# A change to a kernel

A Trainium2 kernel in raw Bass. Each change is traced through the code before it is run; then its result is given, and at the end why.

## The inputs

From the reference program:

~~~python
kernel_name = 'mk_cond_seq_d4_seqx_r4_2cd273'
~~~

The reference program's inputs, by name, type and shape:

~~~text
x: float32 [4, 512, 256]
cond_256: float32 [4, 64]
L0_cond_weight: float32 [256]
L0_cond_bias: float32 [256]
L0_cond_lin_w: float32 [256, 64]
L0_cond_lin_b: float32 [256]
L1_cond_Wd: float32 [128, 256]
L1_cond_bd: float32 [128]
L1_cond_Wu: float32 [256, 128]
L1_cond_bu: float32 [256]
L1_cond_Wdd: float32 [32768, 64]
L1_cond_bdd: float32 [32768]
L1_cond_Wdu: float32 [32768, 64]
L1_cond_bdu: float32 [32768]
L2_cond_norm_w: float32 [256, 64]
L2_cond_up_w: float32 [2048, 256]
L2_cond_down_w: float32 [256, 1024]
L3_cond_attn_gamma_w: float32 [256, 64]
L3_cond_attn_beta_w: float32 [256, 64]
L3_cond_W_q: float32 [256, 256]
L3_cond_W_k: float32 [256, 256]
L3_cond_W_v: float32 [256, 256]
L3_cond_W_o: float32 [256, 256]
L3_cond_attn_alpha_w: float32 [256, 64]
L3_cond_ffn_gamma_w: float32 [256, 64]
L3_cond_ffn_beta_w: float32 [256, 64]
L3_cond_gate_w: float32 [1024, 256]
L3_cond_hidden_w: float32 [1024, 256]
L3_cond_out_w: float32 [256, 1024]
L3_cond_out_b: float32 [256]
L3_cond_ffn_alpha_w: float32 [256, 64]
~~~

## The kernel

This version passes the check below. Parts that the changes do not touch are left out, as marked.

~~~python
from contextlib import ExitStack
import concourse.bass as bass
from concourse import mybir
F32 = mybir.dt.float32
F32R = mybir.dt.float32r
BF16 = mybir.dt.bfloat16
ACT = mybir.ActivationFunctionType
ALU = mybir.AluOpType
AX = mybir.AxisListType
B, L, D = 4, 512, 256
P = 128
C = D // P
T = L // P
CND = 64
BN = 128
FF = 1024
FT = FF // P
HID = 1024
HT = HID // P
NH, DH = 16, 16
G = 4
NG = NH // G
VW = DH + 1
SCALE = 0.25
MAGIC = 12582912.0
HYP_SCALE = 0.1
KROWS = 3 * 32
SROWS = KROWS + 2
V_W, V_BIAS, V_LINB, V_BD, V_BU = 0, 2, 4, 6, 7
Q_B0, Q_S2, Q_GA, Q_BA, Q_GF, Q_BF = 0, 2, 4, 6, 8, 10
NQ = 12
HP = 8
SLOT = 2
HALF = L // 2
QK_BANK = (2, 3, 7, 4)
TURN_MAX = (9, 6, 6)
TURN_HEADS = 12
RING = 3
LEAD = 3
def build(nc, x, cond_t, cond_blk, vec_w, alpha_w, vecs, out_b, hyp_base, hyp_bias, hyp_w,
          up_w, down_w, qk_w, vo_w, gh_w, out_w, out):
    ctx = ExitStack()
    with ctx:
        def sb(name, shape, dt=F32):
            return ctx.enter_context(nc.sbuf_tensor(name, shape, dt))
        def sem(name):
            return ctx.enter_context(nc.semaphore(name))
# ... lines 48 to 53 left out
        hypw = sb("hypw", [P, B, 2 * D])
        alphaw = sb("alphaw", [CND, 2 * D])
        ident = sb("ident", [P, P])
        ident16 = sb("ident16", [P, P], BF16)
        vec = sb("vec", [P, 9])
        w_sq = sb("w_sq", [P, C])
        prm_all = sb("prm_all", [P, B, NQ])
        prm = sb("prm", [P, NQ])
        condT = sb("condT", [CND, B])
        cond_bc = sb("cond_bc", [CND, P])
        hblk = sb("hblk", [P, 32])
        alpha = sb("alpha", [P, 2 * D])
        alpha_ob = sb("alpha_ob", [P, D])
        outb = sb("outb", [P, D])
# ... lines 68 to 90 left out
        def keys_of(g):
            return kst[(g + 2) % 3]
        def cut(first_col, columns, **dims):
            v = arena[:, first_col:first_col + columns]
            if not dims:
                return v
            names = " ".join(dims)
            first = list(dims)[:-1]
            return v.rearrange(f"p ({names}) -> p {names}", **{k: dims[k] for k in first})
# ... lines 100 to 109 left out
        x_tok = cut(4096, 1024, t=T, d=D)
# ... lines 111 to 115 left out
        xn3 = cut(0, 1024, t=T, d=D)
        xn4 = cut(8192, 1024, t=T, d=D)
        oS = cut(8192, 1024, r=2, n=L)
        qT8 = cut(8192, 1024).bitcast(BF16).rearrange("p (r f n) -> p r f n", r=2, f=FT)
        oT = cut(6144, 1024, c=C, n=L)
        tmpz = cut(0, 1024, t=T, d=D)
        piece = cut(0, 4096, r=2, g=4, n=512)
        vecw_in = arena[0:CND, 4096:4096 + 6 * D]
        down_in = hypw[:, :, :].rearrange("p b n -> p (b n)")
        bias_in = vow[:, 0, :]
        hy = cut(6144, 2048, h=2, s=2, n=512)
        stage = cut(8192, 1024, r=2, n=512)
        ones = alpha_ob[:, 0:P]
        base = alpha
        hyp_out = nc.dram_tensor("hyp_out", (2, 8, HP * 4 * 512), F32, kind="Internal").ap()
        psum = ctx.enter_context(nc.psum_tensor("psum", [P, 8, 512], F32))
        bank = [psum[:, i, :] for i in range(8)]
        first_dn = bank[6]
        small_in, hblk_in, vow_in, stage_in, down_sem, piece_in, hyp_moved, x_in = (
            [sem("small_in"), sem("hblk_in"), sem("vow_in"), [sem("stage_in0"), sem("stage_in1")], sem("down_in_s"),
             [sem(f"piece_in{i}") for i in range(3)], sem("hyp_moved"), sem("x_in")])
        hyp_stored = [sem("hyp_stored0"), sem("hyp_stored1")]
        keys_free = sem("keys_free")
        queries_in = [sem(f"queries_in{i}") for i in range(3)]
        keys_in = [sem(f"keys_in{i}") for i in range(3)]
        hblk_set = sem("hblk_set")
        act_zero, keys_ones = sem("act_zero"), sem("keys_ones")
        rows_in, out_done = sem("rows_in"), sem("out_done")
        pool_ready = sem("pool_ready")
        d_held, d_whi = sem("dve_held"), sem("dve_whi")
        chain = sem("dve_chain")
        pchain = sem("pool_chain")
        e_half = sem("pe_half")
        (e_prm, e_hyp, e_wsum, e_alpha, e_l0T, e_down, e_up, e_x2tok, e_vg, e_qT, e_y, e_n1T, e_qk, e_v,
         e_max, e_maxT, e_score, e_pvk, e_oT, e_onT, e_wo, e_n2T, e_gh, e_out) = [
            sem("pe_" + n) for n in ("prm hyp wsum alpha l0T down up x2tok vg qT y n1T qk v max maxT score "
                                     "pvk oT onT wo n2T gh out").split()]
        (a_tanh, a_hyp, a_whi, a_sd0, a_x1, a_dn, a_h2, a_x2tok, a_ss2, a_sd2, a_gelu, a_round, a_qT, a_ss3,
         a_sd3, a_h3, a_qk, a_v, a_mrow, a_p, a_o, a_onT, a_ss4, a_sd4, a_h4, a_silu) = [
            sem("act_" + n) for n in ("tanh hyp whi sd0 x1 dn h2 x2tok ss2 sd2 gelu round qT ss3 sd3 h3 qk v "
                                      "mrow p o onT ss4 sd4 h4 silu").split()]
        (d_const, d_wabs, d_downq, d_wlo, d_prm, d_base, d_hyp, d_batch, d_mv, d_xn, d_x1, d_dn, d_x2, d_h2,
# ... lines 158 to 166 left out
                    splits.append((src[:, c, n:n + 512], dst[0][:, c, n:n + 512], dst[1][:, c, n:n + 512]))
        for f in range(0, HT, 2):
            splits.append(tuple(w[:, f:f + 2, :] for w in (out_w, *outw)))
        NU = NG * G * T
        FIRST_MAX = G * T + LEAD
        def max_tiles(g, k):
            return min(NU, FIRST_MAX + 3 * (G * T * g + k + 1) // 2)
        NSPLIT = len(splits)
        NPIECE = 2 * HP
        FETCH_AT = NSPLIT // 2 + 1
        AT_PARAMS, AT_WSUM, AT_TURN, AT_DOWN = 1, 6, 4, 12
        SMALL = 7
        block = ctx.enter_context(nc.Block())
        @block.sync
        def _(sp):
            def load_piece(n):
                m, s = n // HP, n % HP
                if n >= 2:
                    sp.wait_ge(e_hyp, n - 1)
                sp.dma_start(piece[:, n % 2, :, :], hyp_w[m].rearrange("p (g s n) -> p g s n", g=4, s=HP)[:, :, s, :]
                             ).then_inc(piece_in[n % 2], 16)
            sp.dma_start(hblk[:, 0:8], cond_blk).then_inc(hblk_in, 16)
            load_piece(0)
            sp.dma_start(condT[:, :], cond_t).then_inc(small_in, 16)
            sp.dma_start(vec[:, :], vecs).then_inc(small_in, 16)
            sp.dma_start(vecw_in, vec_w).then_inc(small_in, 16)
            load_piece(1)
            sp.dma_start(down_in, down_w).then_inc(down_sem, 16)
            sp.dma_start(alpha[:, :], hyp_base).then_inc(small_in, 16)
            sp.dma_start(bias_in, hyp_bias).then_inc(small_in, 16)
            sp.dma_start(alphaw[:, :], alpha_w).then_inc(small_in, 16)
            sp.dma_start(outb[:, :], out_b.partition_broadcast(P)).then_inc(small_in, 16)
            sp.wait_ge(e_prm, 1)
            sp.dma_start(x_tok[:, :, :], x[0:L, :].rearrange("(t p) d -> p t d", p=P)).then_inc(x_in, 16)
            for n in range(2, NPIECE):
                load_piece(n)
                if n == 4:
                    sp.wait_ge(d_base, 1)
                    sp.dma_start(vow[:, :, :], vo_w).then_inc(vow_in, 16)
            def stack_q(b, g):
                if g >= 3:
                    sp.wait_ge(e_score, b * (NG * T * G) + T * G * (g - 2))
                if g == 2:
                    sp.wait_ge(act_zero, b + 1)
                for k, part in enumerate((0, 1, 0)):
                    for e in range(2):
                        src = split[32 * g + DH * e:32 * g + DH * e + DH, 4 * part:4 * part + 2, :]
                        dst = qst[g % 3][32 * k + DH * e:32 * k + DH * e + DH, e::2, :]
                        sp.dma_start(dst.bitcast(F32), src.bitcast(F32)).then_inc(queries_in[g % 3], 16)
            def maxima_rows(b, g):
                sp.wait_ge(a_mrow, b * NG + g + 1)
                sp.wait_ge(d_mrow, b * NG + g + 1)
                for k in range(2):
                    dst = qst[g % 3][KROWS + k:KROWS + k + 1, :, :].rearrange("p i (t n) -> p (i t) n", t=T)
                    sp.dma_start(dst.bitcast(F32), mrow[k][:, :].bitcast(F32)).then_inc(rows_in, 16)
            def batch(b, last):
                if not last:
                    sp.wait_ge(d_x3, b * T + T)
                    sp.dma_start(x_tok[:, :, :], x[bass.ds(b * L + L, L), :].rearrange("(t p) d -> p t d", p=P)
                                 ).then_inc(x_in, 16)
                sp.wait_ge(a_qk, b * 4 + 2)
                sp.wait_ge(d_qk, b * 4 + 2)
                for g in range(3):
                    stack_q(b, g)
                maxima_rows(b, 0)
                maxima_rows(b, 1)
                stack_q(b, 3)
                maxima_rows(b, 2)
                maxima_rows(b, 3)
                sp.wait_ge(d_outs, b * 2 + 2)
                sp.dma_start(out[bass.ds(b * L, L), :].rearrange("(t p) d -> p t d", p=P), x4_tok[:, :, :]
                             ).then_inc(out_done, 16)
            with sp.Fori(0, B - 1) as b:
                batch(b, False)
            batch(B - 1, True)
            sp.wait_ge(out_done, 16 * B + 16)
        POOL_READY = 6
        @block.gpsimd
        def _(pool):
            pool.memset(hblk[:, 8:32], 0.0).then_inc(hblk_set, 1)
            pool.memset(ident[:, :], 0.0).then_inc(pchain, 1)
            pool.memset(ident16[:, :], 0.0).then_inc(pchain, 1)
            pool.wait_ge(pchain, 2)
            for m in (ident, ident16):
                pool.affine_select(out=m[:, :], in_=m[:, :], compare_op=ALU.not_equal, fill=1.0, base=0,
                                   pattern=[[-1, P]], channel_multiplier=1).then_inc(pool_ready, 1)
            for i in range(2):
                pool.memset(qst[i][:, :, :].bitcast(F32), 0.0).then_inc(pool_ready, 1)
            pool.memset(kst[2][:, :, :].bitcast(F32), 1.0).then_inc(pool_ready, 1)
            pool.memset(vals[:, :, :, :], 1.0).then_inc(pool_ready, 1)
            def stack_k(b, g):
                if g >= 3:
                    pool.wait_ge(keys_ones, b * 2 + 2)
                    pool.wait_ge(e_score, b * (NG * T * G) + T * G * (g - 2))
                    pool.sem_inc(keys_free, 1)
                for k, part in enumerate((0, 0, 1)):
                    src = split[32 * g:32 * g + 32, 4 * part + 2:4 * part + 4, :]
                    pool.dma_start(keys_of(g)[32 * k:32 * k + 32, :, :].bitcast(F32), src.bitcast(F32)
                                   ).then_inc(keys_in[g % 3], 16)
            def load_stage(n):
                if n >= 2:
                    pool.wait_ge(d_wlo, n - 1)
                src = splits[n][0]
                dst = stage[:, n % 2, :]
                if len(src.shape) == 3:
                    dst = dst.rearrange("p (a b) -> p a b", b=src.shape[2])
                pool.dma_start(dst, src).then_inc(stage_in[n % 2], 16)
            def fetch(m):
                for hf in range(2):
                    pool.wait_ge(hyp_stored[hf], 16 * 4 * (m + 1) * HP // SLOT // 2)
                if m == 0:
                    pool.wait_ge(d_downq, 1)
                    for r in range(C):
                        pool.dma_start(hypw[:, :, r * BN:(r + 1) * BN],
                                       hyp_out[0, 4 * r:4 * r + 4, :].rearrange("b (p n) -> p b n", p=P)
                                       ).then_inc(hyp_moved, 16)
                else:
                    for r in range(2):
                        pool.dma_start(hypw[CND * r:CND * r + CND, :, D:2 * D],
                                       hyp_out[1, 4 * r:4 * r + 4, :].rearrange("b (p n) -> p b n", p=CND)
                                       ).then_inc(hyp_moved, 16)
            for n in range(NSPLIT):
                load_stage(n)
                if n == FETCH_AT:
                    fetch(0)
            fetch(1)
            pool.wait_ge(pool_ready, POOL_READY)
            with pool.Fori(0, B) as b:
                pool.wait_ge(e_vg, b * 8 + 1)
                pool.sem_inc(keys_free, 1)
                pool.memset(qst[2][:, :, :].bitcast(F32), 0.0).then_inc(act_zero, 1)
                pool.wait_ge(act_zero, b + 1)
                pool.wait_ge(a_qk, b * 4 + 4)
                pool.wait_ge(d_qk, b * 4 + 4)
                pool.sem_inc(keys_free, 1)
                stack_k(b, 0)
                stack_k(b, 1)
                for i in range(2):
                    pool.memset(kst[i][KROWS:SROWS, :, :].bitcast(F32), 1.0).then_inc(keys_ones, 1)
                stack_k(b, 2)
                stack_k(b, 3)
        @block.scalar
        def _(s):
            def tanh():
                s.wait_ge(e_prm, 1)
                for c in range(C):
                    s.activation(prm_all[:, :, Q_B0 + c], bank[0][:, 4 * c:4 * c + 4], ACT.Tanh,
                                 bias=vec[:, V_LINB + c:V_LINB + c + 1]).then_inc(a_tanh, 1)
            def store(h):
                m, k = h * SLOT // HP, h * SLOT % HP
                s.wait_ge(a_hyp, SLOT * (h + 1))
                for g in range(4):
                    col = (g * HP + k) * 512
                    s.dma_start(hyp_out[m, :, col:col + SLOT * 512],
                                hy[32 * g:32 * g + 8, h % 2, :, :].rearrange("p s n -> p (s n)")
                                ).then_inc(hyp_stored[h % 2], 16)
            def hyp(n):
                s.wait_ge(e_hyp, n + 1)
                h = n // SLOT
                if h >= 2:
                    s.wait_ge(hyp_stored[h % 2], 16 * 4 * (h // 2))
                s.activation(hy[:, h % 2, n % SLOT, :], bank[1 + n % 2], ACT.Copy,
                             scale=HYP_SCALE).then_inc(a_hyp, 1)
                if n % SLOT == SLOT - 1:
                    store(h)
            def weights(n):
                s.wait_ge(stage_in[n % 2], 16 * (n // 2 + 1))
                src = stage[:, n % 2, :]
                dst = splits[n][1]
                if len(dst.shape) == 3:
                    src = src.rearrange("p (a b) -> p a b", b=dst.shape[2])
                s.activation(dst, src, ACT.Copy).then_inc(a_whi, 1)
            def affine(b, done, src, cols, col_s, col_b, hi, signal, full=fT):
                for k in range(2):
                    for c in range(C):
# ... lines 342 to 345 left out
                        s.activation(to, src(c), ACT.Identity, scale=scale,
                                     bias=prm[:, col_b + c:col_b + c + 1]).then_inc(signal, 1)
            def half_affine(b, h, done, bank_no, col_s, col_b, hi, signal):
                s.wait_ge(done, b * 2 + h + 1)
                affine(b, None, lambda c: bank[bank_no][:, HALF * c:HALF * c + HALF],
                       slice(HALF * h, HALF * h + HALF), col_s, col_b, hi, signal)
            def square(tiles, src, spare, ss, signal):
                for t in tiles:
                    s.activation(spare[:, t, :], src[:, t, :], ACT.Square,
                                 accum_out=stat[:, ss, t:t + 1]).then_inc(signal, 1)
            def root(tiles, ss, sd, rooted):
                s.activation(stat[:, sd, tiles], stat[:, ss, tiles], ACT.Sqrt, scale=1.0 / D,
                             bias=eps6).then_inc(rooted, 1)
            def deviation(f):
                s.wait_ge(d_mv, f + 1)
                s.activation(stat[:, SD0, :], mv[:, :, 1], ACT.Sqrt, bias=eps5).then_inc(a_sd0, 1)
            def front_x1(f, full=fT):
                s.wait_ge(d_batch, f + 1)
                affine(f, e_l0T, lambda c: bank[4 + c], slice(0, L), None, Q_B0, inp[0], a_x1, full)
            def front_bottleneck(f, full=dn_f):
                s.wait_ge(e_down, f + 1)
                for dst in (dn_s[0], full):
                    s.activation(dst, bank[4], ACT.Relu, bias=vec[:, V_BD:V_BD + 1]).then_inc(a_dn, 1)
            def front_h2(f):
                for c in range(C):
                    s.wait_ge(d_x2, f * C + c + 1)
                    s.activation(inp[0][:, c, :], x2T[:, c, :], ACT.Copy,
                                 scale=prm[:, Q_S2 + c:Q_S2 + c + 1]).then_inc(a_h2, 1)
                for k in range(2):
                    s.wait_ge(e_x2tok, f * 2 + k + 1)
                    s.activation(x2_tok[:, 2 * k:2 * k + 2, :].rearrange("p t d -> p (t d)"), bank[4 + k],
                                 ACT.Copy).then_inc(a_x2tok, 1)
            def front_rms(f):
                s.wait_ge(a_x2tok, f * 2 + 2)
                square(range(T), x2_tok, squares["L2"], SS2, a_ss2)
                s.wait_ge(a_ss2, f * T + T)
                root(slice(0, T), SS2, SD2, a_sd2)
            def batch(b, last):
                def rounded(t):
                    s.wait_ge(d_scale, b * T + t + 1)
                    s.activation(hbuf[:, t % 2, :], hbuf[:, t % 2, :], ACT.Identity, scale=stat[:, SQ, t:t + 1],
                                 bias=magic).then_inc(a_round, 1)
                def qt(t):
                    s.wait_ge(e_qT, b * T + t + 1)
                    if t >= 2:
                        s.wait_ge(e_y, b * T + t - 1)
                    s.activation(qT8[:, t % 2, :, :].rearrange("p f n -> p (f n)"), bank[4].bitcast(BF16),
                                 ACT.Copy).then_inc(a_qT, 1)
                s.wait_ge(d_rs2, b + 1)
                for t in range(T):
                    for j in range(2):
                        n = 2 * t + j
                        s.wait_ge(e_vg, b * 8 + n + 1)
                        if n >= 2:
                            s.wait_ge(d_h, b * 8 + n - 1)
# ... lines 401 to 420 left out
                for n in range(4):
                    s.wait_ge(e_qk, b * 4 + n + 1)
                    s.activation(qk_s[0][n], bank[QK_BANK[n]], ACT.Copy, scale=SCALE if n < 2 else 1.0
                                 ).then_inc(a_qk, 1)
                for h in range(2):
                    s.wait_ge(e_v, b * 2 + h + 1)
                    s.activation(vals[:, 2 * h:2 * h + 2, :, 0:DH],
                                 bank[5 + h].rearrange("p (t h d) -> p t h d", t=2, h=NH), ACT.Copy
                                 ).then_inc(a_v, 1)
                def maxima_out(g):
                    s.wait_ge(e_maxT, b * NG + g + 1)
                    if g >= 1:
                        s.wait_ge(rows_in, b * (NG * 32) + 32 * g)
                    s.activation(mrow[0][:, :], bank[7][0:G * T, 0:P], ACT.Copy, scale=-1.0).then_inc(a_mrow, 1)
                def heads_copy(g):
                    s.wait_ge(e_pvk, b * (NG * T) + T * (g + 1))
                    if g >= 2:
                        s.wait_ge(e_oT, b * NG + g - 1)
                    s.activation(oS[:, g % 2, :], bank[6], ACT.Copy).then_inc(a_o, 1)
                def heads_turned(c):
                    s.wait_ge(e_onT, b * C + c + 1)
                    if c == 0:
                        s.wait_ge(out_done, b * 16 + 16)
                    s.activation(oT[:, c, :], bank[0], ACT.Copy).then_inc(a_onT, 1)
                maxima_out(0)
                for g in range(NG):
                    for k in range(T * G):
                        n = g * T * G + k
                        kb, i = k // G, k % G
                        s.wait_ge(e_score, b * (NG * T * G) + n + 1)
                        if i == 0 and g * T + kb >= 2:
                            s.wait_ge(e_pvk, b * (NG * T) + g * T + kb - 1)
                        s.activation(probs[:, kb % 2, i, :], bank[3 + n % RING], ACT.Exp).then_inc(a_p, 1)
                        if k == 4 and g >= 1:
                            heads_copy(g - 1)
                        if g + 1 < NG and k == TURN_MAX[g] + 1:
                            maxima_out(g + 1)
                        if k == 9 and g == NG - 1:
                            heads_turned(0)
                s.activation(warm[:, :], eps6, ACT.Sqrt)
# ... lines 461 to 478 left out
                    if f == 3 and not last:
                        front_bottleneck(b + 1)
                    if f == 6 and not last:
                        front_h2(b + 1)
                    if f == 7 and not last:
                        front_rms(b + 1)
            s.wait_ge(small_in, 16 * SMALL)
            ns = 0
            for n in range(NPIECE):
                hyp(n)
                if n == AT_PARAMS:
                    tanh()
                    deviation(0)
                if n == AT_TURN:
                    front_x1(0, x2T)
                if n == AT_DOWN:
                    front_bottleneck(0, first_dn)
                while ns < min(NSPLIT, (n + 1) * NSPLIT // (NPIECE - 1)) and n >= AT_PARAMS:
                    weights(ns)
# ... lines 498 to 504 left out
        def _(v):
            count = [0]
            def step(ins):
                count[0] += 1
                ins.then_inc(chain, 1)
                v.wait_ge(chain, count[0])
            v.memset(eps5, 1e-5)
            v.memset(eps6, 1e-6)
            v.memset(magic, MAGIC)
            v.memset(ones, 1.0).then_inc(d_const, 1)
            def target():
                v.wait_ge(small_in, 16 * SMALL)
                v.scalar_tensor_tensor(base[:, :], bias_in, HYP_SCALE, base[:, :], ALU.mult,
                                       ALU.add).then_inc(d_base, 1)
            def ternary():
                v.wait_ge(down_sem, 16)
                v.tensor_reduce(wstat[:, 0:1], down_in, AX.X, ALU.add, apply_absolute_value=True).then_inc(d_wabs, 1)
                v.wait_ge(e_wsum, 1)
                step(v.tensor_scalar(wstat[:, 1:2], bank[3][:, 0:1], 1.0 / (FF * D), 1e-5, ALU.mult, ALU.max))
                step(v.reciprocal(wstat[:, 2:3], wstat[:, 1:2]))
                step(v.tensor_scalar(down_in, down_in, wstat[:, 2:3], MAGIC, ALU.mult, ALU.add))
                step(v.tensor_scalar(down_in, down_in, MAGIC, 1.0, ALU.subtract, ALU.min))
                v.tensor_scalar(downq[:, :, :].rearrange("p f d -> p (f d)"), down_in, -1.0, None,
                                ALU.max).then_inc(d_downq, 1)
            def parameters():
                for c in range(C):
                    w, bias = vec[:, V_W + c:V_W + c + 1], vec[:, V_BIAS + c:V_BIAS + c + 1]
                    b0 = prm_all[:, :, Q_B0 + c]
                    step(v.tensor_scalar(b0, b0, bias, w, ALU.add, ALU.mult))
                    step(v.tensor_scalar(b0, b0, bias, None, ALU.add))
                    step(v.tensor_scalar(prm_all[:, :, Q_S2 + c], bank[0][:, 4 * (C + c):4 * (C + c) + 4], 1.0, None,
                                         ALU.add))
                for k in range(8):
                    v.tensor_copy(prm_all[:, :, Q_GA + k], bank[0][:, 4 * (2 * C + k):4 * (2 * C + k) + 4])
                step(v.tensor_tensor(w_sq[:, :], vec[:, V_W:V_W + C], vec[:, V_W:V_W + C], ALU.mult))
            def weights(n):
                v.wait_ge(a_whi, n + 1)
                src, (_, hi, lo) = stage[:, n % 2, :], splits[n]
                if len(hi.shape) == 3:
                    src = src.rearrange("p (a b) -> p a b", b=hi.shape[2])
                v.tensor_tensor(lo, src, hi, ALU.subtract).then_inc(d_wlo, 1)
            def subtract(lo, full, hi, signal):
                v.tensor_tensor(lo, full, hi, ALU.subtract).then_inc(signal, 1)
            def lo_parts(count, ready, hi, lo, signal, cols=slice(0, L), full=fT):
                for c in range(C):
                    v.wait_ge(ready, count * (2 * C) + C + c + 1)
                    subtract(lo[:, c, cols], full[:, c, cols], hi[:, c, cols], signal)
            def front_stats(f):
                v.wait_ge(x_in, f * 16 + 16)
                for t in range(T):
                    v.bn_stats(bn[:, t, :], x_tok[:, t, :]).then_inc(d_bn, 1)
                v.wait_ge(d_bn, f * T + T)
                v.sem_inc(d_held, 1)
                for t in range(T):
                    ins = v.bn_aggr(mv[:, t, :], bn[:, t, :])
                ins.then_inc(d_mv, 1)
            def front_params(f):
                v.tensor_copy(prm[:, :], prm_all[:, bass.ds(f, 1), :].rearrange("p o q -> p (o q)")
                              ).then_inc(d_batch, 1)
                v.wait_ge(a_sd0, f + 1)
                v.reciprocal(stat[:, RS0, :], stat[:, SD0, :]).then_inc(d_rs0, 1)
            def front_norm(f):
                v.wait_ge(d_rs0, f + 1)
                for t in range(T):
                    v.tensor_scalar(x_tok[:, t, :], x_tok[:, t, :], mv[:, t, 0:1], stat[:, RS0, t:t + 1],
                                    ALU.subtract, ALU.mult).then_inc(d_xn, 1)
            def front_weights(f):
                wb = hypw[:, bass.ds(f, 1), :].rearrange("p o n -> p (o n)")
                v.tensor_copy(hyp_s[0], wb).then_inc(d_whi, 1)
                v.wait_ge(d_whi, f + 2)
                subtract(hyp_s[1], wb, hyp_s[0], d_hyp)
            def first_weights(m):
                cols = slice(D * m, D * m + D)
                v.wait_ge(hyp_moved, 16 * 2 * (m + 1))
                v.wait_ge(d_base, 1)
                v.tensor_tensor(hypw[:, :, cols], hypw[:, :, cols],
                                base[:, cols].unsqueeze(1).to_broadcast([P, B, D]), ALU.add).then_inc(d_hyps, 1)
                v.wait_ge(d_hyps, m + 1)
                v.tensor_copy(hyp_s[0][:, cols], hypw[:, 0, cols]).then_inc(d_whi, 1)
                v.wait_ge(d_whi, m + 1)
                subtract(hyp_s[1][:, cols], hypw[:, 0, cols], hyp_s[0][:, cols], d_hyp)
            def front_bottleneck(f, full=dn_f):
                v.wait_ge(a_dn, f * 2 + 2)
                subtract(dn_s[1], full, dn_s[0], d_dn)
            def front_x2(f, c, full=fT):
                v.wait_ge(e_up, f * C + c + 1)
                v.scalar_tensor_tensor(x2T[:, c, :], bank[5 - c], vec[:, V_BU + c:V_BU + c + 1],
                                       full[:, c, :], ALU.add, ALU.add).then_inc(d_x2, 1)
            def front_h2(f):
                for c in range(C):
                    v.wait_ge(a_h2, f * C + c + 1)
                    v.scalar_tensor_tensor(inp[1][:, c, :], x2T[:, c, :], prm[:, Q_S2 + c:Q_S2 + c + 1],
                                           inp[0][:, c, :], ALU.mult, ALU.subtract).then_inc(d_h2, 1)
            def front_rms(f):
                v.wait_ge(a_sd2, f + 1)
                v.reciprocal(stat[:, RS2, :], stat[:, SD2, :]).then_inc(d_rs2, 1)
            def batch(b, last):
                v.tensor_copy(cond_bc[:, :], condT[:, bass.ds(b, 1)].to_broadcast([CND, P])).then_inc(d_prm, 1)
                v.wait_ge(d_rs2, b + 1)
                def quantised(t):
                    v.wait_ge(a_round, b * T + t + 1)
                    if t >= 2:
                        v.wait_ge(e_qT, b * T + t - 1)
                    v.tensor_scalar(q16[:, t % 2, :], hbuf[:, t % 2, :], MAGIC, 127.0, ALU.subtract,
                                    ALU.min).then_inc(d_q, 1)
                def down_out(t):
                    v.wait_ge(e_y, b * T + t + 1)
                    v.wait_ge(d_dq, b * T + t + 1)
                    v.scalar_tensor_tensor(x3_tok[:, t, :], bank[5 + t % 2][:, 0:D], stat[:, DQ, t:t + 1],
                                           x2_tok[:, t, :], ALU.mult, ALU.add).then_inc(d_x3, 1)
                def alphas():
                    v.wait_ge(e_alpha, b + 1)
                    v.tensor_copy(alpha[:, :], bank[7]).then_inc(d_alpha, 1)
                    v.wait_ge(d_alpha, b + 1)
                    v.tensor_tensor(alpha_ob[:, :], alpha[:, D:2 * D], outb[:, :], ALU.mult)
                for t in range(T):
# ... lines 621 to 636 left out
                    v.wait_ge(d_am, b * T + t + 1)
                    v.tensor_scalar(amc, am, 1e-5, 1.0 / 127.0, ALU.max, ALU.mult).then_inc(d_amc, 1)
                    v.wait_ge(d_amc, b * T + t + 1)
                    v.reciprocal(sq, amc).then_inc(d_scale, 1)
                    v.tensor_scalar(dq, amc, wstat[:, 1:2], None, ALU.mult).then_inc(d_dq, 1)
                    if t >= 2:
                        down_out(t - 2)
# ... lines 644 to 661 left out
                def maxima(u):
                    g, k = u // (G * T), u % (G * T)
                    v.wait_ge(e_max, b * NU + u + 1)
                    if k == 0 and g >= 2:
                        v.wait_ge(e_maxT, b * NG + g - 1)
                    v.reduce_max(mx[:, g % 2, k:k + 1], bank[u % RING], AX.X).then_inc(d_max, 1)
                def maxima_lo(g):
                    v.wait_ge(a_mrow, b * NG + g + 1)
                    v.scalar_tensor_tensor(mrow[1][:, :], bank[7][0:G * T, 0:P], -1.0, mrow[0][:, :], ALU.mult,
                                           ALU.subtract).then_inc(d_mrow, 1)
# ... lines 672 to 710 left out
                v.tensor_tensor(x3_tok[:, :, :], x4_tok[:, :, :],
                                alpha_ob[:, :].unsqueeze(1).to_broadcast([P, T, D]), ALU.add).then_inc(d_ob, 1)
                for f in range(HT):
                    v.wait_ge(a_silu, b * HT + f + 1)
# ... lines 715 to 747 left out
                    front_rms(b + 1)
            v.sem_inc(out_done, 16)
            ns = 0
            for n in range(NPIECE):
                if n == AT_PARAMS:
                    v.wait_ge(a_tanh, C)
                    parameters()
                    front_stats(0)
                    front_params(0)
                    front_norm(0)
                    target()
                if n == AT_TURN:
                    lo_parts(0, a_x1, inp[0], inp[1], d_x1, full=x2T)
                    ternary()
                if n == AT_DOWN - 1:
                    first_weights(0)
                if n == AT_DOWN:
                    front_bottleneck(0, first_dn)
                while ns < min(NSPLIT, (n + 1) * NSPLIT // (NPIECE - 1)) and n >= AT_PARAMS:
                    weights(ns)
                    ns += 1
            first_weights(1)
            front_x2(0, 0, x2T)
            front_x2(0, 1, x2T)
            front_h2(0)
            front_rms(0)
            with v.Fori(0, B - 1) as b:
                batch(b, False)
            batch(B - 1, True)
        @block.tensor
        def _(pe):
            def parameters():
                pe.wait_ge(small_in, 16 * 3)
                for k in range(12):
                    ins = pe.matmul(bank[0][:, 4 * k:4 * k + 4], vecw_in[:, P * k:P * k + P], condT[:, :],
                                    start=True, stop=True)
                ins.then_inc(e_prm, 1)
            def weight_sum():
                pe.wait_ge(d_const, 1)
                pe.wait_ge(d_wabs, 1)
                pe.matmul(bank[3][:, 0:1], ones, wstat[:, 0:1], start=True, stop=True).then_inc(e_wsum, 1)
            def hyp(n):
                pe.wait_ge(piece_in[n % 2], 16 * (n // 2 + 1))
                if n >= 2:
                    pe.wait_ge(a_hyp, n - 1)
                for g in range(4):
                    ins = pe.matmul(bank[1 + n % 2][32 * g:32 * g + 32, :], hblk[:, :], piece[:, n % 2, g, :],
                                    start=True, stop=True, tile_position=(0, 32 * g))
                ins.then_inc(e_hyp, 1)
            def product(dst, lhs, rhs, chunks, start=True, stop=True, skip=False, lo_ready=None):
                terms = [(c, a, 0) for c in chunks for a in (0, 1)] + [(c, 0, 1) for c in chunks]
                for n, (c, a, z) in enumerate(terms):
                    if z == 1 and lo_ready is not None:
                        pe.wait_ge(*lo_ready)
                        lo_ready = None
                    ins = pe.matmul(dst, lhs(a, c), rhs(z, c), start=start and n == 0,
                                    stop=stop and n == len(terms) - 1, skip_group_check=skip)
                return ins
            def turn(b, ready, signal, banks, src):
                for c in range(C):
                    for t in range(T):
                        if c == 0:
                            pe.wait_ge(ready, b * T + t + 1)
                        ins = pe.transpose(banks[c][:, P * t:P * t + P], src[:, t, P * c:P * c + P], ident[:, :])
                    ins.then_inc(signal, 1)
            def turn_half(b, h, ready, signal, dst, src):
                for t in (2 * h, 2 * h + 1):
                    pe.wait_ge(ready, b * T + t + 1)
                    for c in range(C):
                        col = HALF * c + P * (t % 2)
                        ins = pe.transpose(dst[:, col:col + P], src[:, t, P * c:P * c + P], ident[:, :])
                ins.then_inc(signal, 1)
            def front_turn(f):
                turn(f, d_xn, e_l0T, (bank[4], bank[5]), x_tok)
            def front_down(f, first=False):
                pe.wait_ge(d_hyp, 1 if first else f + 2)
                pe.wait_ge(d_x1, f * C + C)
                product(bank[4], lambda a, c: hyp_s[a][:, c * BN:(c + 1) * BN], lambda a, c: inp[a][:, c, :],
                        range(C)).then_inc(e_down, 1)
            def front_up(f):
                pe.wait_ge(d_hyp, f + 2)
                pe.wait_ge(d_dn, f + 1)
                for m in range(C):
                    product(bank[5 - m], lambda a, c: hyp_s[a][:, D + P * m:D + P * m + P],
                            lambda a, c: dn_s[a], range(1)).then_inc(e_up, 1)
            def front_x2tok(f):
                pe.wait_ge(d_x2, f * C + C)
                for k in range(2):
                    for t in (2 * k, 2 * k + 1):
                        for c in range(C):
                            ins = pe.transpose(bank[4 + k][:, (t % 2) * D + P * c:(t % 2) * D + P * c + P],
                                               x2T[:, c, P * t:P * t + P], ident[:, :])
                    ins.then_inc(e_x2tok, 1)
            def batch(b, last):
                pe.wait_ge(d_h2, b * C + C)
                def turn_q(t):
# ... lines 844 to 848 left out
                    for f in range(FT):
                        ins = pe.transpose(bank[4].bitcast(BF16)[:, P * f:P * f + P],
                                           q16[:, t % 2, P * f:P * f + P], ident16[:, :])
                    ins.then_inc(e_qT, 1)
                def down(t):
                    pe.wait_ge(a_qT, b * T + t + 1)
                    if t >= 2:
# ... lines 856 to 879 left out
                def project(h, n):
                    cols = slice(HALF * h, HALF * h + HALF)
                    product(bank[QK_BANK[n]][:, cols], lambda a, c: qkw[a][:, c, P * n:P * n + P],
                            lambda a, c: inp[a][:, c, cols], range(C),
                            lo_ready=(d_h3, b * 4 + 2 * h + 2) if n == 0 else None
                            ).then_inc(e_half if h == 0 else e_qk, 1)
# ... lines 886 to 950 left out
                def turn_out(c):
                    pe.wait_ge(d_on, b * NG + 2 * (c + 1))
                    for t in range(T):
                        ins = pe.transpose(bank[0][:, P * t:P * t + P], otok[:, t, P * c:P * c + P], ident[:, :])
                    ins.then_inc(e_onT, 1)
# ... lines 956 to 1049 left out
def kernel(**inputs):
# ... lines 1051 to 1054 left out
    def chunked(w):
        return w.T.reshape(w.shape[1] // P, P, w.shape[0]).transpose(1, 0, 2)
    def grouped(w):
        return w.reshape(P, C, NG, 2, 2 * DH).transpose(0, 1, 3, 2, 4).reshape(P, C, D)
    cond_t = a["cond_256"].T
# ... lines 1060 to 1062 left out
    def cols(w):
        return w.reshape(-1, P).T
    vecs = np.concatenate([cols(a[k]) for k in ("L0_cond_weight", "L0_cond_bias", "L0_cond_lin_b",
                                                "L1_cond_bd", "L1_cond_bu")], axis=1)
    vec_w = np.concatenate([a[k].T for k in ("L0_cond_lin_w", "L2_cond_norm_w", "L3_cond_attn_gamma_w",
                                             "L3_cond_attn_beta_w", "L3_cond_ffn_gamma_w",
                                             "L3_cond_ffn_beta_w")], axis=1)
    alpha_w = np.concatenate([a["L3_cond_attn_alpha_w"].T, a["L3_cond_ffn_alpha_w"].T], axis=1)
    def hyp_cols(wd, wu):
        return np.concatenate([wd.T.reshape(C, P, BN).transpose(1, 0, 2).reshape(P, D), wu.T], axis=1)
    hyp_base = hyp_cols(a["L1_cond_Wd"], a["L1_cond_Wu"])
    hyp_bias = hyp_cols(a["L1_cond_bdd"].reshape(BN, D), a["L1_cond_bdu"].reshape(D, BN))
# ... lines 1075 to 1088 left out
    args = [nc.dram_tensor(k, v.shape, mybir.dt.from_np(v.dtype), kind="ExternalInput").ap()
            for k, v in arrays.items()]
    args.append(nc.dram_tensor("out_x", (B * L, D), F32, kind="ExternalOutput").ap())
# ... lines 1092 to 1095 left out
~~~

## The check

Each version is built for the chip and then run in the instruction-level simulator with its race detector on. The run must end, and the outputs must be finite and agree with the reference within bounds. A version can fail by a data race, a semaphore race, a deadlock, NaN or inf, wrong values, a read of memory that it has not written, or a refusal by the build. The simulator fills memory that was never written with NaN and refuses most reads of bytes that still belong to an earlier tile.

## Change 1, to the kernel above

~~~diff
--- before.py
+++ after.py
@@ -30,6 +30,7 @@
 Q_B0, Q_S2, Q_GA, Q_BA, Q_GF, Q_BF = 0, 2, 4, 6, 8, 10
 NQ = 12
 HP = 8
+HALF_PIECE = 256
 SLOT = 2
 HALF = L // 2
 QK_BANK = (2, 3, 7, 4)
@@ -119,7 +120,7 @@
         qT8 = cut(8192, 1024).bitcast(BF16).rearrange("p (r f n) -> p r f n", r=2, f=FT)
         oT = cut(6144, 1024, c=C, n=L)
         tmpz = cut(0, 1024, t=T, d=D)
-        piece = cut(0, 4096, r=2, g=4, n=512)
+        piece = cut(0, 4096, r=4, g=4, n=HALF_PIECE)
         vecw_in = arena[0:CND, 4096:4096 + 6 * D]
         down_in = hypw[:, :, :].rearrange("p b n -> p (b n)")
         bias_in = vow[:, 0, :]
@@ -131,9 +132,9 @@
         psum = ctx.enter_context(nc.psum_tensor("psum", [P, 8, 512], F32))
         bank = [psum[:, i, :] for i in range(8)]
         first_dn = bank[6]
-        small_in, hblk_in, vow_in, stage_in, down_sem, piece_in, hyp_moved, x_in = (
-            [sem("small_in"), sem("hblk_in"), sem("vow_in"), [sem("stage_in0"), sem("stage_in1")], sem("down_in_s"),
-             [sem(f"piece_in{i}") for i in range(3)], sem("hyp_moved"), sem("x_in")])
+        small_in, params_in, hblk_in, vow_in, stage_in, down_sem, piece_in, hyp_moved, x_in = (
+            [sem("small_in"), sem("params_in"), sem("hblk_in"), sem("vow_in"), [sem("stage_in0"), sem("stage_in1")], sem("down_in_s"),
+             [sem(f"piece_in{i}") for i in range(4)], sem("hyp_moved"), sem("x_in")])
         hyp_stored = [sem("hyp_stored0"), sem("hyp_stored1")]
         keys_free = sem("keys_free")
         queries_in = [sem(f"queries_in{i}") for i in range(3)]
@@ -142,13 +143,14 @@
         act_zero, keys_ones = sem("act_zero"), sem("keys_ones")
         rows_in, out_done = sem("rows_in"), sem("out_done")
         pool_ready = sem("pool_ready")
+        x_first = sem("x_first_in")
         d_held, d_whi = sem("dve_held"), sem("dve_whi")
         chain = sem("dve_chain")
         pchain = sem("pool_chain")
-        e_half = sem("pe_half")
-        (e_prm, e_hyp, e_wsum, e_alpha, e_l0T, e_down, e_up, e_x2tok, e_vg, e_qT, e_y, e_n1T, e_qk, e_v,
+        e_half, e_piece = sem("pe_half"), sem("pe_piece")
+        (e_prm, e_wsum, e_alpha, e_l0T, e_down, e_up, e_x2tok, e_vg, e_qT, e_y, e_n1T, e_qk, e_v,
          e_max, e_maxT, e_score, e_pvk, e_oT, e_onT, e_wo, e_n2T, e_gh, e_out) = [
-            sem("pe_" + n) for n in ("prm hyp wsum alpha l0T down up x2tok vg qT y n1T qk v max maxT score "
+            sem("pe_" + n) for n in ("prm wsum alpha l0T down up x2tok vg qT y n1T qk v max maxT score "
                                      "pvk oT onT wo n2T gh out").split()]
         (a_tanh, a_hyp, a_whi, a_sd0, a_x1, a_dn, a_h2, a_x2tok, a_ss2, a_sd2, a_gelu, a_round, a_qT, a_ss3,
          a_sd3, a_h3, a_qk, a_v, a_mrow, a_p, a_o, a_onT, a_ss4, a_sd4, a_h4, a_silu) = [
@@ -170,39 +172,58 @@
         NU = NG * G * T
         FIRST_MAX = G * T + LEAD
         def max_tiles(g, k):
-            return min(NU, FIRST_MAX + 3 * (G * T * g + k + 1) // 2)
+            n = G * T * g + k + 1
+            return min(NU, FIRST_MAX + n + min(n, 10) // 2)
         NSPLIT = len(splits)
         NPIECE = 2 * HP
-        FETCH_AT = NSPLIT // 2 + 1
-        AT_PARAMS, AT_WSUM, AT_TURN, AT_DOWN = 1, 6, 4, 12
-        SMALL = 7
+        HYP_BANK = (1, 2, 7)
+        AT_PARAMS, AT_STATS, AT_TURN, AT_WSUM, AT_DOWN = 1, 3, 4, 6, 12
+        SMALL = 4
         block = ctx.enter_context(nc.Block())
         @block.sync
         def _(sp):
-            def load_piece(n):
-                m, s = n // HP, n % HP
-                if n >= 2:
-                    sp.wait_ge(e_hyp, n - 1)
-                sp.dma_start(piece[:, n % 2, :, :], hyp_w[m].rearrange("p (g s n) -> p g s n", g=4, s=HP)[:, :, s, :]
-                             ).then_inc(piece_in[n % 2], 16)
+            def load(p):
+                m, s, col = p // (2 * HP), p % (2 * HP) // 2, p % 2 * HALF_PIECE
+                if p >= 4:
+                    sp.wait_ge(e_piece, p - 3)
+                sp.dma_start(piece[:, p % 4, :, :],
+                             hyp_w[m].rearrange("p (g s n) -> p g s n", g=4, s=HP)[:, :, s, col:col + HALF_PIECE]
+                             ).then_inc(piece_in[p % 4], 16)
+            def fetch(m):
+                for hf in range(2):
+                    sp.wait_ge(hyp_stored[hf], 16 * 4 * (m + 1) * HP // SLOT // 2)
+                if m == 0:
+                    sp.wait_ge(d_downq, 1)
+                    for r in range(C):
+                        sp.dma_start(hypw[:, :, r * BN:(r + 1) * BN],
+                                     hyp_out[0, 4 * r:4 * r + 4, :].rearrange("b (p n) -> p b n", p=P)
+                                     ).then_inc(hyp_moved, 16)
+                else:
+                    for r in range(2):
+                        sp.dma_start(hypw[CND * r:CND * r + CND, :, D:2 * D],
+                                     hyp_out[1, 4 * r:4 * r + 4, :].rearrange("b (p n) -> p b n", p=CND)
+                                     ).then_inc(hyp_moved, 16)
             sp.dma_start(hblk[:, 0:8], cond_blk).then_inc(hblk_in, 16)
-            load_piece(0)
-            sp.dma_start(condT[:, :], cond_t).then_inc(small_in, 16)
-            sp.dma_start(vec[:, :], vecs).then_inc(small_in, 16)
-            sp.dma_start(vecw_in, vec_w).then_inc(small_in, 16)
-            load_piece(1)
-            sp.dma_start(down_in, down_w).then_inc(down_sem, 16)
-            sp.dma_start(alpha[:, :], hyp_base).then_inc(small_in, 16)
-            sp.dma_start(bias_in, hyp_bias).then_inc(small_in, 16)
-            sp.dma_start(alphaw[:, :], alpha_w).then_inc(small_in, 16)
-            sp.dma_start(outb[:, :], out_b.partition_broadcast(P)).then_inc(small_in, 16)
-            sp.wait_ge(e_prm, 1)
-            sp.dma_start(x_tok[:, :, :], x[0:L, :].rearrange("(t p) d -> p t d", p=P)).then_inc(x_in, 16)
-            for n in range(2, NPIECE):
-                load_piece(n)
-                if n == 4:
+            load(0)
+            sp.dma_start(condT[:, :], cond_t).then_inc(params_in, 16)
+            sp.dma_start(vec[:, :], vecs).then_inc(params_in, 16)
+            sp.dma_start(vecw_in, vec_w).then_inc(params_in, 16)
+            for p in range(1, 2 * NPIECE):
+                load(p)
+                if p == 4:
+                    sp.dma_start(alpha[:, :], hyp_base).then_inc(small_in, 16)
+                    sp.dma_start(bias_in, hyp_bias).then_inc(small_in, 16)
+                if p == 6:
+                    sp.dma_start(down_in, down_w).then_inc(down_sem, 16)
+                if p == 8:
+                    sp.dma_start(alphaw[:, :], alpha_w).then_inc(small_in, 16)
+                    sp.dma_start(outb[:, :], out_b.partition_broadcast(P)).then_inc(small_in, 16)
+                if p == 20:
                     sp.wait_ge(d_base, 1)
                     sp.dma_start(vow[:, :, :], vo_w).then_inc(vow_in, 16)
+                if p == 2 * (AT_DOWN - 1):
+                    fetch(0)
+            fetch(1)
             def stack_q(b, g):
                 if g >= 3:
                     sp.wait_ge(e_score, b * (NG * T * G) + T * G * (g - 2))
@@ -271,25 +292,8 @@
                 if len(src.shape) == 3:
                     dst = dst.rearrange("p (a b) -> p a b", b=src.shape[2])
                 pool.dma_start(dst, src).then_inc(stage_in[n % 2], 16)
-            def fetch(m):
-                for hf in range(2):
-                    pool.wait_ge(hyp_stored[hf], 16 * 4 * (m + 1) * HP // SLOT // 2)
-                if m == 0:
-                    pool.wait_ge(d_downq, 1)
-                    for r in range(C):
-                        pool.dma_start(hypw[:, :, r * BN:(r + 1) * BN],
-                                       hyp_out[0, 4 * r:4 * r + 4, :].rearrange("b (p n) -> p b n", p=P)
-                                       ).then_inc(hyp_moved, 16)
-                else:
-                    for r in range(2):
-                        pool.dma_start(hypw[CND * r:CND * r + CND, :, D:2 * D],
-                                       hyp_out[1, 4 * r:4 * r + 4, :].rearrange("b (p n) -> p b n", p=CND)
-                                       ).then_inc(hyp_moved, 16)
             for n in range(NSPLIT):
                 load_stage(n)
-                if n == FETCH_AT:
-                    fetch(0)
-            fetch(1)
             pool.wait_ge(pool_ready, POOL_READY)
             with pool.Fori(0, B) as b:
                 pool.wait_ge(e_vg, b * 8 + 1)
@@ -321,11 +325,11 @@
                                 hy[32 * g:32 * g + 8, h % 2, :, :].rearrange("p s n -> p (s n)")
                                 ).then_inc(hyp_stored[h % 2], 16)
             def hyp(n):
-                s.wait_ge(e_hyp, n + 1)
+                s.wait_ge(e_piece, 2 * (n + 1))
                 h = n // SLOT
                 if h >= 2:
                     s.wait_ge(hyp_stored[h % 2], 16 * 4 * (h // 2))
-                s.activation(hy[:, h % 2, n % SLOT, :], bank[1 + n % 2], ACT.Copy,
+                s.activation(hy[:, h % 2, n % SLOT, :], bank[HYP_BANK[n % 3]], ACT.Copy,
                              scale=HYP_SCALE).then_inc(a_hyp, 1)
                 if n % SLOT == SLOT - 1:
                     store(h)
@@ -451,7 +455,7 @@
                         if i == 0 and g * T + kb >= 2:
                             s.wait_ge(e_pvk, b * (NG * T) + g * T + kb - 1)
                         s.activation(probs[:, kb % 2, i, :], bank[3 + n % RING], ACT.Exp).then_inc(a_p, 1)
-                        if k == 4 and g >= 1:
+                        if k == 3 and g >= 1:
                             heads_copy(g - 1)
                         if g + 1 < NG and k == TURN_MAX[g] + 1:
                             maxima_out(g + 1)
@@ -482,12 +486,15 @@
                         front_h2(b + 1)
                     if f == 7 and not last:
                         front_rms(b + 1)
-            s.wait_ge(small_in, 16 * SMALL)
+            s.wait_ge(params_in, 16 * 3)
             ns = 0
             for n in range(NPIECE):
                 hyp(n)
                 if n == AT_PARAMS:
                     tanh()
+                    s.dma_start(x_tok[:, :, :], x[0:L, :].rearrange("(t p) d -> p t d", p=P)
+                                ).then_inc(x_first, 16)
+                if n == AT_STATS:
                     deviation(0)
                 if n == AT_TURN:
                     front_x1(0, x2T)
@@ -516,9 +523,10 @@
                 v.wait_ge(small_in, 16 * SMALL)
                 v.scalar_tensor_tensor(base[:, :], bias_in, HYP_SCALE, base[:, :], ALU.mult,
                                        ALU.add).then_inc(d_base, 1)
-            def ternary():
+            def absolute_sum():
                 v.wait_ge(down_sem, 16)
                 v.tensor_reduce(wstat[:, 0:1], down_in, AX.X, ALU.add, apply_absolute_value=True).then_inc(d_wabs, 1)
+            def ternary():
                 v.wait_ge(e_wsum, 1)
                 step(v.tensor_scalar(wstat[:, 1:2], bank[3][:, 0:1], 1.0 / (FF * D), 1e-5, ALU.mult, ALU.max))
                 step(v.reciprocal(wstat[:, 2:3], wstat[:, 1:2]))
@@ -549,8 +557,11 @@
                 for c in range(C):
                     v.wait_ge(ready, count * (2 * C) + C + c + 1)
                     subtract(lo[:, c, cols], full[:, c, cols], hi[:, c, cols], signal)
-            def front_stats(f):
-                v.wait_ge(x_in, f * 16 + 16)
+            def front_stats(f, first=None):
+                if first is not None:
+                    v.wait_ge(first, 16)
+                else:
+                    v.wait_ge(x_in, f * 16)
                 for t in range(T):
                     v.bn_stats(bn[:, t, :], x_tok[:, t, :]).then_inc(d_bn, 1)
                 v.wait_ge(d_bn, f * T + T)
@@ -577,9 +588,10 @@
                 cols = slice(D * m, D * m + D)
                 v.wait_ge(hyp_moved, 16 * 2 * (m + 1))
                 v.wait_ge(d_base, 1)
-                v.tensor_tensor(hypw[:, :, cols], hypw[:, :, cols],
-                                base[:, cols].unsqueeze(1).to_broadcast([P, B, D]), ALU.add).then_inc(d_hyps, 1)
-                v.wait_ge(d_hyps, m + 1)
+                for some in (slice(0, 1), slice(1, B)):
+                    v.tensor_tensor(hypw[:, some, cols], hypw[:, some, cols], base[:, cols].unsqueeze(1)
+                                    .to_broadcast([P, some.stop - some.start, D]), ALU.add).then_inc(d_hyps, 1)
+                v.wait_ge(d_hyps, 2 * m + 1)
                 v.tensor_copy(hyp_s[0][:, cols], hypw[:, 0, cols]).then_inc(d_whi, 1)
                 v.wait_ge(d_whi, m + 1)
                 subtract(hyp_s[1][:, cols], hypw[:, 0, cols], hyp_s[0][:, cols], d_hyp)
@@ -751,13 +763,17 @@
             for n in range(NPIECE):
                 if n == AT_PARAMS:
                     v.wait_ge(a_tanh, C)
+                    v.wait_ge(params_in, 16 * 3)
                     parameters()
-                    front_stats(0)
+                if n == AT_STATS:
+                    front_stats(0, x_first)
                     front_params(0)
                     front_norm(0)
                     target()
                 if n == AT_TURN:
                     lo_parts(0, a_x1, inp[0], inp[1], d_x1, full=x2T)
+                    absolute_sum()
+                if n == AT_WSUM + 1:
                     ternary()
                 if n == AT_DOWN - 1:
                     first_weights(0)
@@ -771,13 +787,14 @@
             front_x2(0, 1, x2T)
             front_h2(0)
             front_rms(0)
+            v.wait_ge(d_hyps, 4)
             with v.Fori(0, B - 1) as b:
                 batch(b, False)
             batch(B - 1, True)
         @block.tensor
         def _(pe):
             def parameters():
-                pe.wait_ge(small_in, 16 * 3)
+                pe.wait_ge(params_in, 16 * 3)
                 for k in range(12):
                     ins = pe.matmul(bank[0][:, 4 * k:4 * k + 4], vecw_in[:, P * k:P * k + P], condT[:, :],
                                     start=True, stop=True)
@@ -787,13 +804,16 @@
                 pe.wait_ge(d_wabs, 1)
                 pe.matmul(bank[3][:, 0:1], ones, wstat[:, 0:1], start=True, stop=True).then_inc(e_wsum, 1)
             def hyp(n):
-                pe.wait_ge(piece_in[n % 2], 16 * (n // 2 + 1))
-                if n >= 2:
-                    pe.wait_ge(a_hyp, n - 1)
-                for g in range(4):
-                    ins = pe.matmul(bank[1 + n % 2][32 * g:32 * g + 32, :], hblk[:, :], piece[:, n % 2, g, :],
-                                    start=True, stop=True, tile_position=(0, 32 * g))
-                ins.then_inc(e_hyp, 1)
+                if n >= 3:
+                    pe.wait_ge(a_hyp, n - 2)
+                for p in (2 * n, 2 * n + 1):
+                    pe.wait_ge(piece_in[p % 4], 16 * (p // 4 + 1))
+                    col = p % 2 * HALF_PIECE
+                    for g in range(4):
+                        ins = pe.matmul(bank[HYP_BANK[n % 3]][32 * g:32 * g + 32, col:col + HALF_PIECE],
+                                        hblk[:, :], piece[:, p % 4, g, :], start=True, stop=True,
+                                        tile_position=(0, 32 * g))
+                    ins.then_inc(e_piece, 1)
             def product(dst, lhs, rhs, chunks, start=True, stop=True, skip=False, lo_ready=None):
                 terms = [(c, a, 0) for c in chunks for a in (0, 1)] + [(c, 0, 1) for c in chunks]
                 for n, (c, a, z) in enumerate(terms):
~~~

### Trace

1. Diff order.
   - `HALF_PIECE`; `piece` becomes 4 slots of [4,256] in arena 0..4095.
   - New `params_in` and `x_first`; four `piece_in`; `e_hyp` becomes `e_piece`.
   - `max_tiles` formula; `HYP_BANK`, `AT_STATS`, `SMALL` 4.
   - SP: half-piece loads, small loads respread, `fetch` arrives from Pool.
   - Scalar: `e_piece` wait, banks 1/2/7, `heads_copy` at k 3, first x load, `deviation` at 3.
   - Vector: `front_stats` wait, split ternary, split `first_weights`, `d_hyps` wait 4.
   - PE: `params_in`, `hyp` by halves.

2. Piece ring. r=4, g=4, n=256 gives 4096 columns, as before. p=0: m 0, s 0, col 0. p=15: m 0, s 7, col 256. p=31: m 1, s 7, col 256. `load(p)` for p≥4 waits `e_piece` ≥ p-3, the increment of piece p-4; for p=4 that is 1, for p=31 it is 28. PE waits `piece_in[p % 4]` ≥ 16*(p//4+1): p=4 needs 32, p=31 needs 128. A slot is reloaded only after PE consumed it and its count, so each semaphore has one DMA in flight. The Trainium skill asks for one semaphore per in-flight slot, and this has it.

3. PSUM for `hyp`. n=0,1,2,3 use banks 1,2,7,1. At n=3 PE waits `a_hyp` ≥ 1, the read of n=0; at n=15 it waits 13, the read of n=12, same bank 1. Scalar reads at `e_piece` ≥ 2(n+1), after both halves. Does the second `start=True` spoil the first half? It clears bits over the bank and quadrant, not data, as the Trainium skill's PSUM page says, and nothing accumulates. Outputs are [32,256] with a 32-row column tile, legal.

4. Bank 7 outside `hyp`. Its last prologue read is n=14. Batch 0 on PE begins with `pe.wait_ge(d_h2, b * C + C)`. Vector's `front_h2` waits on `a_h2` and also follows `first_weights(1)`, which needs `hyp_moved` 64, hence `hyp_stored` 256, hence scalar n=15. Bank 7 is free by then.

5. Parameters. condT, vec and vecw give `params_in` 48; PE, scalar and vector each wait 48, the full total. `small_in` now counts base, bias, alphaw and outb: 64 = 16*4, waited in `target`. alphaw is read by PE in batch 0, after `d_h2` from vector, which passed `target`. bias_in lives in `vow`; the `vow` load at p=20 waits `d_base` 1.

6. First x load. x_tok (4096..5119) overlays `vecw_in`. Scalar issues the DMA after `tanh()`, whose `s.wait_ge(e_prm, 1)` covers all twelve matmuls in PE order. `front_stats(0, x_first)` waits 16. For f=1 the wait is `x_in` 16, the load issued in SP batch 0; f=3 waits 48, the third. Counts agree.

7. Startup order. Vector n=3 needs `x_first`; scalar issued it at n=1. Scalar `deviation(0)` at n=3 waits `d_mv`; vector reaches it after weights for n≤2, which scalar has already done. `target` needs the p=8 loads: `load(8)` waits `e_piece` 5, in PE n=2. `absolute_sum` needs down_w at p=6, waiting `e_piece` 3. PE's placement of `front_turn` and `weight_sum` is left out; if keyed on AT_TURN 4 and AT_WSUM 6, vector feeds them at n=3 and n=4.

8. Fetch on SP. At p=22, `load(22)` waits `e_piece` 19 (PE n=9), then `hyp_stored` ≥ 128 each: h=0,2 and h=1,3, four DMAs of 16 apiece. `d_downq` comes from vector n=7. Can SP starve that? Pieces 0..22 cover n≤10, so scalar and PE pass 7 freely. Vector needs `hyp_moved` only at n=11. No cycle. Could fetch(1)'s increments satisfy the wait for 32? fetch(1) needs all stores, including n=15; scalar at n=12 waits `e_down`, PE's `front_down(0)` waits `d_hyp` 1, and vector gives that only after its wait for 32. Ordered.

9. Could fetch(0) overwrite `down_in` still in use? The last `down_in` read carries `d_downq`, which SP awaits. hyp_out reads follow the completed stores. Sources and destinations are F32, so moving from Pool to SP needs no cast.

10. `first_weights`. Slices [0:1] and [1:4] increment `d_hyps` to 1,2 then 3,4. For m=0 the wait is 1, for m=1 it is 3: batch row 0 only, which is all that is read. Rows 1..3 are read by `front_weights` in the batches and `base` is overwritten by `alphas`; both follow `v.wait_ge(d_hyps, 4)`. Vector instructions are FIFO, so waits 1 and 3 name the intended writes.

11. `parameters()` and `front_params` no longer run at the same `n`. Its copies are followed by a `step`, whose chain wait comes after them; closed.

12. `max_tiles`. Old 19+3n//2, new 19+n+min(n,10)//2. g=0,k=8: n=9, 32 in both. g=1,k=6: n=23, old 53, new 47. g=1,k=7: 48. g=2,k=6: 63; k=7: 64. Group 2's maxima need 48 tiles and group 3's 64. `TURN_MAX` is 6, and scalar takes the turned maxima at k=7. If PE turned at k=6 after issuing 47 tiles, it would wait for ever. The turning position and the loops calling `max_tiles` are left out. The printed consumer sits at k=7, where the count is exactly enough. This stays open as a hang risk. At the end n=64 gives 64, so all tiles are issued.

13. `heads_copy` at k=3. It waits on the last `pvk` of the prior group, fed by probs already written. Exp k=3 has signalled before the wait, so score bank 3+n%3 is released through tile 16g+6. PE's pvk position is left out; nothing printed closes a cycle. `oS` reuse still waits `e_oT`.

14. Weighing. Prologue buffers, banks and counts close on printed waits. The riskiest new access is fetch(0) into `hypw` from SP, closed by `sp.wait_ge(d_downq, 1)`. The only open doubt is step 12's margin, one tile short at k=6 and exact at k=7, which would be a hang. The printed lines establish no fault, so a pass is forecast with reserve.

Verdict before the run: it passes the check (chance of passing: 62 in 100).

### Result

The version deadlocked.

~~~text
DeadlockException: Deadlock detected!
simulate(): machine quiescent with 10 timeline(s) still parked — deadlock:
  Core 0: PE waits for DVE, DVE waits for PE.
  The program has branches, so an instruction said to be still to come may never run.
  Core 0: PE is stuck at I-3298 (Matmult, kernel.py:942): dve_max (Sem206) is 47 and must be >= 48. DVE I-1673 (TensorReduce, kernel.py:679) adds 1 on each pass of its loop, and DVE is stuck in that loop at I-1866; 127 more instructions would add to it.
  Core 0: DVE is stuck at I-1866 (TensorReduce, kernel.py:679): pe_max (Sem148) is 47 and must be >= 48. PE I-3021 (Matmult, kernel.py:934) adds 1 on each pass of its loop, and PE is stuck in that loop at I-3298; 127 more instructions would add to it.
  Core 0: PL is stuck at I-335 (EventSemaphore, just before kernel.py:301): pe_vg (Sem142) is 8 and must be >= 9. PE I-2742 (Matmult, kernel.py:823) adds 1 on each pass of its loop, and PE is stuck in that loop at I-3298; 15 more instructions would add to it.
  Core 0: SP is stuck at I-200 (EventSemaphore, just before kernel.py:242): act_mrow (Sem176) is 2 and must be >= 3. ACT I-652 (Activation, 
~~~

## Trying a fix

Step 12 found this. The message supplies its missing PE order: `pe_max` and `dve_max` both stand at 47, `max_tiles(1, 6)`, while PE's Matmult needs `dve_max` 48, group 2's last maximum. Group 2's turn would likewise meet 63 of 64. The new `max_tiles` return line needs one tile more.

~~~diff
--- before.py
+++ after.py
@@ -174,5 +174,5 @@
         def max_tiles(g, k):
             n = G * T * g + k + 1
-            return min(NU, FIRST_MAX + n + min(n, 10) // 2)
+            return min(NU, FIRST_MAX + n + min(n, 12) // 2)
         NSPLIT = len(splits)
         NPIECE = 2 * HP
~~~

`max_tiles(1, 6)` becomes 19+23+6 = 48 and `max_tiles(2, 6)` becomes 64, so both turns find their maxima issued; `max_tiles(0, 9)` stays 34, above 32. No count exceeds the original formula's, and tile 48 still follows group 1's turn, so the larger lead should close no cycle. What remains is a fault hidden behind the hang, in the earlier `heads_copy` or in left-out lines of later batches. Chance of passing: 84 in 100.

The patched version passed the check.

The run confirms that every wait is now met and the outputs agree in the simulator; the patched version was not run on a chip. The patch cures the fault by issuing one more maximum tile ahead from n = 12 until the cap, so that much of the change's shorter lead is given up. That PE turns group 2 at k=6, after issuing that trip's tiles, fits the counts but rests on left-out lines. The 63 of 64 tiles concerns the turn of group 3's maxima, made while score group 2 runs, and not a turn of group 2's maxima; that shortfall never ran alone.

## Why change 1 failed

The deciding rule is arithmetic on the code: a wait can end only if no increment that it needs, directly or through another engine, lies behind that same wait. Here the turn on PE needs `dve_max` 48, VectorE needs `pe_max` 48 for it, and PE issues that tile only after the turn. Before the change, with the same `TURN_MAX`, the formula gave 19 + 69//2 = 53 at g=1, k=6, and the cap of 64 at g=2, k=6. A chip would hang likewise: the debugging page of the Trainium skill lists unsatisfiable semaphore waits as a cause.

The trace in hindsight. Step 12 computed the deciding number and then set it aside: "The printed consumer sits at k=7, where the count is exactly enough." That consumer is ScalarE's `maxima_out`, which waits on `e_maxT` and is not what must find 48 tiles issued. The turn that raises `e_maxT` is on PE. The printed `k == TURN_MAX[g] + 1` places the scalar read one trip after index 6, which pointed to a PE turn at k=6. Group 0 alone had slack there: 34 against 32 at k=9. Step 14 gave a shortfall of one tile the weight of a doubt about margin and forecast a pass. The patched version raises the count and leaves both turning indices alone.

To carry over. When a change slows a producer's run-ahead formula, recompute the issued count at each consumer's turn index on the producing engine itself, and require it to reach the running total through the last tile of the group being turned. A later index at which another engine reads the result does not supply the missing tile.
